# A change to a kernel

A Trainium2 kernel in raw Bass. Each change is traced through the code before it is run; then its result is given, and at the end why.

## The kernel

This version passes the check below. Parts that the changes do not touch are left out, as marked.

~~~python
import numpy as np
import concourse.bass as bass
from concourse import mybir
from concourse.alu_op_type import AluOpType as ALU
from contextlib import ExitStack
BATCH, FIELDS, DIM = 2048, 39, 16
MAPS = 128
HALF = MAPS // 2
ROWS = 128
GROUPS = BATCH // ROWS
CHAN = DIM // 2
COLS = ROWS * CHAN
BANK = 512
CHUNKS = 2 * GROUPS
SHIFTS = FIELDS // 2 + 1
PER0 = 3
N0 = -(-SHIFTS // PER0)
N1 = -(-FIELDS // 2)
TILES = N1 + N0 + N1
TRIPLE = FIELDS * PER0
PERIODS = 2
FLAT = FIELDS * DIM
TURNED = -(-FLAT // 128)
PIECE = 2
PIECES = N1 // PIECE
RING0 = 4
D1, D2, D3, DENSE = 272, 512, 256, 16
CTX = 64 + DENSE
PAIRED = range(0, N1)
SQUARED = range(N1, N1 + N0)
LAST = range(N1 + N0, TILES)
PLAN = "FVFPPPFPFFDPFDVFFPFV" "FFFFFFF" "FPFFFVPFDPVFDPPDFPFV"
SPLIT, ON_DVE = "VDP", "VD"
NP, NH = 8, 4
LATE = 2
RELU0_AT, RELU1_AT, RELU2_AT = N1 + N0 - 1 + 3, N1 - 1 + 2, 3
SUB, SUB_D = 3, 2
KEEP_AT = 30
SUM01_AT, SUM2_AT = 27, 14
TURN_AT, COPY_AT, WRITE_AT, GATHER_AT = 13, 15, 16, 20
TURN0_AT, COPY0_AT, WRITE0_AT, GATHER0_AT = 27, 28, 29, 28
GATHERED_AHEAD, SECOND_AT = 25, (1, 5, 9, 10, 10, 13, 14, 17, 19, 21, 21, 23, 25, 26)
EARLY_PIECES, FIRST_PARTS = ((0, 1), (2,)), 2
FIRST_AT = 46
BLOCKS = [range(FIELDS)[128 // DIM * q:128 // DIM * (q + 1)] for q in range(TURNED)]
OFFSET, AFTER = 3, 12
TOP_TILES, FEATS_TILES, FH_TILES = 4, 8, 12
CTX_AT = (3, 6, 8, 12, 14)
CAST_AT, W1L_AT, FEATS_AT = (36, 39), 38, 45
def layer_of(j):
    return 1 if j in PAIRED else 0 if j in SQUARED else 2
def rows_of(j):
    if j in SQUARED:
        return TRIPLE
    t = j if j in PAIRED else j - N1 - N0
    return HALF * min(2, FIELDS - 2 * t)
def shifts_of(u):
    return min(PER0, SHIFTS - PER0 * u)
def stacked(j):
    return PLAN[j] == "V" and rows_of(j) == HALF
def rank(j, kinds):
    return sum(PLAN[i] in kinds for i in range(j))
def slot(j, kinds, ring):
    short = -rank(TILES, kinds) % ring
    whole = rank(TILES, kinds) - short * (ring - 1)
    assert whole >= 0
    r = rank(j, kinds)
    return r % ring if r < whole else (r - whole) % (ring - 1)
WEIGHT_ORDER = [*PAIRED, *LAST, *SQUARED]
PLAIN = [j for j in WEIGHT_ORDER if PLAN[j] == "F"]
PARTED = [j for j in WEIGHT_ORDER if PLAN[j] in SPLIT]
SQUARED_ORDER = [j for j in SQUARED if PLAN[j] == "F"] + [j for j in SQUARED if PLAN[j] in SPLIT]
PLAIN0 = sum(PLAN[j] == "F" for j in SQUARED)
PARTED0 = N0 - PLAIN0
def weight_slot(j):
    return (PLAIN if PLAN[j] == "F" else PARTED).index(j)
def pairs():
    firsts, taken = [], set()
    for j in [*PAIRED[:-2], *LAST[:-2]]:
        if j not in taken and "D" not in PLAN[j:j + 2] and slot(j + 1, PLAN, NP) == slot(j, PLAN, NP) + 1:
            firsts.append(j)
            taken |= {j, j + 1}
    return firsts
def earlier(j, kinds, ring):
    for back, upto in ((0, j), (1, TILES)):
        for i in reversed(range(upto)):
            if PLAN[i] in kinds and slot(i, kinds, ring) == slot(j, kinds, ring):
                return back, i
def gather_slots(behind):
    free = [p for p in range(behind + 1, 2 * TILES) if PLAN[p % TILES] != "P"]
    among = [p for p in free if p % TILES in SQUARED]
    rest = [p for p in free if p % TILES not in SQUARED]
    need = FIELDS - len(among)
    return sorted(among + [rest[i * len(rest) // need] for i in range(need)])
GATHERS = gather_slots(GATHER_AT)
GATHERS0 = (28, 28, 29, 31, 32, 33, 36, 37, 38, 39, 44, 47, 48, 52, 54, 58, 61, 61, 61, 66, 67, 68, 68, 69, 70, 74, 74, 75,
            78, 80, 81, 85, 86, 89, 89, 91, 91, 91, 92)
DOUBLED = pairs()
FIRST_D = [next((j for j in of if PLAN[j] == "D"), None) for of in (PAIRED, LAST)]
assert all(PLAN[j] != "D" or j + SUB_D <= of[-1] for of in (PAIRED, LAST) for j in of)
class Turn:
    def __init__(self, loop, plus):
        self.loop, self.plus = loop, plus
        self.fixed, self.odd = loop is None, plus % 2
    def shift(self, n):
        return Turn(self.loop, self.plus + n)
    def number(self):
        return self.plus
    def real(self):
        return not self.fixed or 0 <= self.plus < CHUNKS
    def count(self, per, plus):
        return self.linear(2 * per, per * self.plus + plus)
    def group(self, per, plus):
        return self.linear(per, per * (self.plus // 2) + plus)
    def linear(self, per, plus):
        return plus if self.fixed else self.loop * per + plus
def turns(engine, emit, loops=GROUPS - 1):
    for j in range(TILES):
        emit(Turn(None, -1), j)
    for p in range(2 * TILES + OFFSET):
        emit(Turn(None, p // TILES), p % TILES)
    with engine.Fori(1, loops) as g:
        for p in range(OFFSET, OFFSET + 2 * TILES):
            emit(Turn(g, p // TILES), p % TILES)
    for p in range(2 * loops * TILES + OFFSET, CHUNKS * TILES + AFTER):
        emit(Turn(None, p // TILES), p % TILES)
def build(nc, a, out):
    f32, f32r, i32 = mybir.dt.float32, mybir.dt.float32r, mybir.dt.int32
    ACT, AX = mybir.ActivationFunctionType, mybir.AxisListType
    ALL = "FVDP"
    plan_f = PLAN.count("F")
    plan_r = TILES - plan_f
    x_periods = nc.dram_tensor("x_periods", (GROUPS, PERIODS, FLAT, ROWS), f32, kind="Internal").ap()
    kept = nc.dram_tensor("features", (GROUPS, 128, 2 * ROWS), f32, kind="Internal").ap()
    ctx = ExitStack()
    with ctx:
        def sb(name, shape, dt=f32):
            return ctx.enter_context(nc.sbuf_tensor(name, shape, dt))
        def ps(name, banks):
            return ctx.enter_context(nc.psum_tensor(name, [128, banks * BANK], f32))
        def sem(name):
            return ctx.enter_context(nc.semaphore(name))
        with nc.sbuf_tensor("spread_r", [128, N1, COLS], f32r) as spread_r:
# ... lines 144 to 146 left out
        w_high = sb("w_high", [128, plan_r, MAPS], f32r)
        w_low = sb("w_low", [128, plan_r, MAPS], f32r)
        ident = sb("ident", [128, 128])
# ... lines 150 to 154 left out
        landed = sb("landed", [ROWS, FIELDS, DIM])
        x = sb("x", [128, TURNED, ROWS])
        with nc.sbuf_tensor("shifted_r", [TRIPLE, RING0, COLS], f32r) as shifted_r, \
                nc.sbuf_tensor("x_thrice_r", [TRIPLE, COLS], f32r) as x_thrice_r:
# ... lines 159 to 165 left out
        with nc.sbuf_tensor("low", [128, NP, COLS], f32r) as low:
            pass
        prod = sb("prod", [128, NP, COLS])
        high = sb("high", [128, NH, COLS], f32r)
        zacc = [ps("zacc_a", 2), ps("zacc_b", 2)]
        maps1, maps2 = ps("maps1", 2), ps("maps2", 2)
        sides = [maps1, maps2]
        s_const = sem("s_const")
        s_parts = sem("s_parts")
        s_plain = sem("s_plain")
        s_w0 = sem("s_w0")
        s_cast = sem("s_cast")
        s_prep = sem("s_prep")
        s_first = sem("s_first")
        s_first_g = [sem(f"s_first_g{q}") for q in range(TURNED)]
        s_first_t = sem("s_first_t")
        s_first_x = sem("s_first_x")
        s_first_w = [sem(f"s_first_w{q}") for q in range(TURNED)]
        s_all = sem("s_all")
        s_ids = sem("s_ids")
        s_mark = sem("s_mark")
        s_gather = sem("s_gather")
        s_turned = sem("s_turned")
        s_x = sem("s_x")
        s_written = sem("s_written")
        s_thrice = sem("s_thrice")
        s_shifted = [sem(f"s_shifted{u}") for u in range(N0)]
        s_spread = [sem(f"s_spread{q}") for q in range(PIECES)]
        s_prod = sem("s_prod")
        s_square = sem("s_square")
        s_round = sem("s_round")
        s_lowv = sem("s_lowv")
# ... lines 198 to 223 left out
        def n_kind(turn, j, kinds):
            at_start = sum(PLAN[i] in kinds for i in SQUARED)
            if turn.fixed and turn.number() < 0:
                return rank(j, kinds) - rank(N1, kinds)
            if turn.fixed and turn.number() == CHUNKS - 1 and j in LAST:
                return turn.count(rank(TILES, kinds), rank(j, kinds))
            return turn.count(rank(TILES, kinds), at_start + rank(j, kinds))
        def low_done(turn, j):
            if PLAN[j] == "P":
                return s_lowp, n_kind(turn, j, "P") + 1
            return s_lowv, n_kind(turn, j, ON_DVE) + 1
        def made(turn, j):
            if PLAN[j] == "D":
                return zacc[(turn.odd + 1) % 2]
            return prod[:, slot(j, ALL, NP), :]
        def n_tile(turn, j, plus=0):
            if turn.fixed and turn.number() < 0:
                return j - N1 + plus
            missing = N0 - LATE if turn.fixed and turn.number() == CHUNKS - 1 and j in LAST else 0
            return turn.count(TILES, N0 + LATE + j - missing + plus)
        def n_late(turn, j):
            return n_tile(turn, j, LATE)
        def tail(of):
            split = [j for j in of if PLAN[j] in SPLIT]
            return split[-1] if split and split[-1] + LATE >= of[-1] else None
        def n_whole(turn, of):
            end = tail(of)
            extra = 1 + (0 if end is None else end + LATE - of[-1])
            return n_tile(turn, of[-1], extra)
        def step_back(turn, j, n):
            for _ in range(n):
                j -= 1
                if j < 0:
                    turn, j = turn.shift(-1), TILES - 1
                    if turn.fixed and turn.number() < 0:
                        return None
                if not has(turn, j):
                    return None
            return turn, j
        def n_prod(turn, j):
            return turn.count(2 * N1, j if j in PAIRED else j - N0)
        def n_square(turn, j):
            return turn.shift(1).count(N0, j - N1)
        def has(turn, j):
            if j in SQUARED:
                return turn.shift(1).real()
            return turn.real()
        def before(turn, j, kinds, ring):
            back, i = earlier(j, kinds, ring)
            then = turn.shift(-back) if back else turn
            if then.fixed and not has(then, i):
                return before(then, i, kinds, ring) if then.number() >= 0 or i in LAST else None
            return then, i
        staged = spread[:, :, :].rearrange("p t c -> p (t c)")
        parts_in = prod[:, 0:4, :].rearrange("p s c -> p (s c)")[:, 0:plan_r * MAPS].rearrange("p (t s) -> p t s", s=MAPS)
        w0_other = prod[0:TRIPLE, 4, 0:N0 * MAPS].rearrange("p (t s) -> p t s", s=MAPS)
        assert plan_r * MAPS <= 4 * COLS and N0 * MAPS <= COLS
        at = [0]
        staged_r = spread_r[:, :, :].rearrange("p t c -> p (t c)")
        def mlp(parts, n):
            at[0] += n
            assert at[0] <= N1 * COLS
            return staged[0:parts, at[0] - n:at[0]], staged_r[0:parts, at[0] - n:at[0]]
        def cut(views, shape):
            return [v.rearrange("p (t n) -> p t n", t=shape) for v in views]
        m_w1, m_w1l = cut(mlp(128, 2 * D2), 2)
        m_w1h = cut(mlp(128, 2 * D2), 2)[1]
        m_w2, m_w2l = cut(mlp(128, 4 * D3), 4)
        m_w2h = cut(mlp(128, 4 * D3), 4)[1]
        top_end = at[0]
        m_dense = shifted[0:DENSE, 0:2, :].rearrange("p s c -> p (s c)")
        m_ctx = shifted_r[0:CTX, 2:4, :].rearrange("p s c -> p (s c)")
        m_w1d, m_wc = x_thrice[0:DENSE, 0:D2], x_thrice_r[0:CTX, D2:2 * D2]
# ... lines 297 to 306 left out
        def mlp_bank(k):
            return zacc[k % 4 // 2][:, k % 2 * BANK:(k % 2 + 1) * BANK]
        PER = BANK // ROWS
        block = ctx.enter_context(nc.Block())
        def turned_in(n):
            return maps1 if n.fixed and n.number() == 2 else maps2
        def first_bank(q):
            return q % 2 * BANK
        PARTS = [(0, 3 * len(BLOCKS[0])), (3 * len(BLOCKS[0]), 4 * len(BLOCKS[0])), (4 * len(BLOCKS[0]), FIELDS)]
        def runs_of(shift, part):
            lo, hi = PARTS[part]
            runs = [(max(0, lo + FIELDS * k - shift), min(FIELDS, hi + FIELDS * k - shift)) for k in range(PERIODS)]
            return [run for run in runs if run[0] < run[1]]
        EXTRA_THRICE = 16 * sum(len(runs_of(FIELDS - s, part)) for s in range(PER0) for part in range(3)) - 16 * PER0
        EXTRA_SHIFTED = [16 * sum(len(runs_of(PER0 * u, part)) for part in range(3)) - 16 if u < RING0 else 0
                         for u in range(N0)]
        def chunk0(first, rows):
            flat = x_periods[0, :, :, :].rearrange("k (f d) b -> (k f) (d b)", d=DIM)
            return flat[first:first + rows, 0:COLS]
        def load_thrice0(engine, part):
            for s in range(PER0):
                for lo, hi in runs_of(FIELDS - s, part):
                    engine.dma_start(x_thrice[s + PER0 * lo:s + PER0 * (hi - 1) + 1:PER0, :], chunk0(FIELDS - s + lo, hi - lo)
                                     ).then_inc(s_thrice, 16)
        def load_shifted0(engine, u, part):
            for lo, hi in runs_of(PER0 * u, part):
                engine.dma_start(shifted[PER0 * lo:PER0 * hi, u, :], chunk0(PER0 * u + lo, hi - lo).unsqueeze(1)
                                 .to_broadcast([hi - lo, PER0, COLS])).then_inc(s_shifted[u], 16)
        def write_block(engine, q):
            rows = min(128, FLAT - 128 * q)
            for k in range(PERIODS):
                engine.dma_start(x_periods[0, k, 128 * q:128 * q + rows, :], x[0:rows, q, :]).then_inc(s_first_w[q], 16)
        @block.sync
        def _(sp):
            ids = a["ids"]
            sp.dma_start(rows_id[:, :], ids[0:ROWS, :]).then_inc(s_first, 16)
            sp.dma_start(all_ids[:, :, :], ids.rearrange("(g p) f -> p g f", p=ROWS)).then_inc(s_all, 16)
            sp.dma_start(ident[:, :], a["ident"]).then_inc(s_const, 16)
            sp.dma_start(parts_in[:, 0:plan_r - PARTED0, :], a["w_parted"]).then_inc(s_parts, 16)
            sp.dma_start(w_plain[0:TRIPLE, plan_f - PLAIN0:plan_f, :], a["w0_ab"][:, 0:PLAIN0, :]).then_inc(s_w0, 16)
            sp.dma_start(w0_other, a["w0_ba"]).then_inc(s_w0, 16)
            if PARTED0:
                sp.dma_start(parts_in[0:TRIPLE, plan_r - PARTED0:plan_r, :], a["w0_ab"][:, PLAIN0:N0, :]).then_inc(s_w0, 16)
            sp.dma_start(w_plain[:, 0:plan_f - PLAIN0, :], a["w_plain"]).then_inc(s_plain, 16)
            sp.dma_start(bias[:, :], a["bias"]).then_inc(s_const, 16)
            sp.dma_start(small[:, :], a["small"]).then_inc(s_const, 16)
            whole = (TURNED - 1) * 128
            def group_of(n):
                return n.group(1, 0)
            def write_x(n):
                sp.wait_ge(s_x, n.group(1, 1))
                for k in range(PERIODS):
                    to = x_periods[bass.ds(group_of(n), 1), k, :, :]
                    sp.dma_start(to[:, 0:whole, :].rearrange("g (q p) b -> (g p) q b", p=128), x[:, 0:TURNED - 1, :]
                                 ).then_inc(s_written, 16)
                    sp.dma_start(to[:, whole:FLAT, :].rearrange("g p b -> (g p) b"), x[0:FLAT - whole, TURNED - 1, :]
                                 ).then_inc(s_written, 16)
            def period(n, first, rows):
                flat = x_periods[bass.ds(group_of(n), 1), :, :, :].rearrange("g k (f d) b -> (g k f) (d b)", d=DIM)
                return flat[first:first + rows, n.odd * COLS:(n.odd + 1) * COLS]
            def load_shifted(n, u):
                if shifts_of(u) == PER0:
                    sp.dma_start(shifted[:, u % RING0, :], period(n, PER0 * u, FIELDS).unsqueeze(1).to_broadcast(
                        [FIELDS, PER0, COLS])).then_inc(s_shifted[u], 16)
                    return
                for s in range(shifts_of(u)):
                    sp.dma_start(shifted[s:TRIPLE - PER0 + s + 1:PER0, u % RING0, :], period(n, PER0 * u, FIELDS)
                                 ).then_inc(s_shifted[u], 16)
            def load_first(n):
                if not n.fixed or n.number() > 1:
                    sp.wait_ge(s_written, n.group(32 * PERIODS, 0))
                for s in range(PER0):
                    sp.dma_start(x_thrice[s:TRIPLE - PER0 + s + 1:PER0, :], period(n, FIELDS - s, FIELDS)
                                 ).then_inc(s_thrice, 16)
                for u in range(RING0):
                    load_shifted(n, u)
            def load_spread(n, q):
                for h in range(2):
                    first = h * FIELDS + 2 * PIECE * q + h
                    tiles = len(range(2 * PIECE * q + h, min(FIELDS, 2 * PIECE * (q + 1)), 2))
                    src = period(n, first, 2 * tiles - 1)[0:2 * tiles - 1:2, :]
                    sp.dma_start(spread[h * HALF:(h + 1) * HALF, PIECE * q:PIECE * q + tiles, :],
                                 src.unsqueeze(0).to_broadcast([HALF, tiles, COLS])).then_inc(s_spread[q], 16)
            for q in range(TURNED):
                sp.wait_ge(s_first_w[q], 16 * PERIODS)
# ... lines 392 to 398 left out
            def load_context():
                sp.wait_ge(s_square, CHUNKS * N0)
                sp.dma_start(m_dense, a["dense_t"]).then_inc(s_dense, 16)
                sp.dma_start(m_w1d, a["w_top1d"]).then_inc(s_dense, 16)
            def load_top():
                sp.dma_start(m_w1, a["w_top1"]).then_inc(s_mlp, 16)
                sp.dma_start(m_w2, a["w_top2"]).then_inc(s_mlp, 16)
            def load_features(n):
                sp.wait_ge(s_kept, 16 * PER * (n + 1))
                sp.dma_start(m_feats[:, PER * n:PER * (n + 1), :, :].rearrange("p g w b -> p g (w b)"),
                             kept[PER * n:PER * (n + 1), :, :].rearrange("g p c -> p g c")).then_inc(s_feats[n], 16)
# ... lines 410 to 445 left out
        def _(pool):
            tables = [a[f"tbl_{f}"] for f in range(FIELDS)]
            nc.gpsimd.memset(mark[:, :], 0.0).then_inc(s_mark, 1)
            def gather(first, last, of=None, rows=rows_id):
                for f in range(first, last):
                    nc.gpsimd.indirect_dma_start(
                        out=landed[:, f, :], out_offset=None, in_=tables[f],
                        in_offset=bass.IndirectOffsetOnAxis(ap=rows[:, f:f + 1], axis=0),
                    ).then_inc(of or s_gather, 16)
            def touch():
                nc.gpsimd.tensor_tensor(mark[:, 0:1], mark[:, 0:1], mark[:, 1:2], ALU.add).then_inc(s_mark, 1)
            def numbers(n, group):
                pool.wait_ge(s_turned, n.group(1, 0))
                pool.wait_ge(s_mark, n.group(2, -3))
                touch()
                nc.gpsimd.tensor_copy(rows_id[:, :], all_ids[:, bass.ds(group, 1), :].rearrange("p g f -> p (g f)")
                                      ).then_inc(s_ids, 1)
                pool.wait_ge(s_ids, n.group(1, -1))
                pool.wait_ge(s_mark, n.group(2, -2))
                touch()
            def low_part(turn, j):
                rows, at_ = rows_of(j), slot(j, ALL, NP)
                pool.wait_ge(s_round, n_kind(turn, j, SPLIT) + 1)
                nc.gpsimd.tensor_tensor(low[0:rows, at_, :], prod[0:rows, at_, :], high[0:rows, slot(j, SPLIT, NH), :],
                                        ALU.subtract).then_inc(s_lowp, 1)
            def gather_second(f):
                if f in BLOCKS[-1]:
                    pool.wait_ge(s_turned, 1)
                elif f % len(BLOCKS[0]) == 0:
                    pool.wait_ge(s_first_t, f // len(BLOCKS[0]) + 1)
                gather(f, f + 1, rows=all_ids[:, 1, :])
            def emit(turn, j):
                if turn.fixed and turn.number() == -1 and j == 0:
                    pool.wait_ge(s_first, 16)
                    for q, fields in enumerate(BLOCKS):
                        gather(fields[0], fields[-1] + 1, s_first_g[q])
                    pool.wait_ge(s_all, 16)
                    for f in range(GATHERED_AHEAD):
                        gather_second(f)
                if PLAN[j] == "P" and has(turn, j):
                    low_part(turn, j)
                if turn.fixed and turn.number() == 0 and j in SECOND_AT:
                    for n in range(SECOND_AT.index(j), SECOND_AT.index(j) + SECOND_AT.count(j)):
                        gather_second(GATHERED_AHEAD + n)
                if turn.fixed and turn.number() == CHUNKS - 2 and j == LAST[0]:
                    pool.wait_ge(s_square, CHUNKS * N0)
                    nc.gpsimd.memset(m_wc.bitcast(f32), 0.0)
                    nc.gpsimd.memset(m_ctx.bitcast(f32), 0.0).then_inc(s_gaps, 1)
                if turn.fixed and turn.number() == CHUNKS - 1 and j == W1L_AT:
                    pool.wait_ge(s_cast_top, 1)
                    nc.gpsimd.tensor_tensor(m_w1l, m_w1, m_w1h, ALU.subtract).then_inc(s_top, 1)
# ... lines 497 to 504 left out
                        gather(f, f + places.count(turn.odd * TILES + j))
            turns(pool, emit, GROUPS - 2)
            pool.wait_ge(s_lowv, n_kind(Turn(None, CHUNKS - 1), LAST[-1], ON_DVE) + 1)
            pool.wait_ge(s_cast_top, 2)
            nc.gpsimd.tensor_tensor(m_w2l, m_w2, m_w2h, ALU.subtract).then_inc(s_top, 1)
        @block.scalar
        def _(act):
            def copy_block(q):
                rows = min(128, FLAT - 128 * q)
                if q < TURNED - 1:
                    act.wait_ge(s_first_t, q + 1)
                else:
                    act.wait_ge(s_turned, 1)
                nc.scalar.activation(x[0:rows, q, :], maps2[0:rows, first_bank(q):first_bank(q) + ROWS], ACT.Copy
                                     ).then_inc(s_first_x if q < TURNED - 1 else s_x, 1)
            act.wait_ge(s_parts, 16)
            parts12 = plan_r - PARTED0
            nc.scalar.activation(w_high[:, 0:parts12, :], parts_in[:, 0:parts12, :], ACT.Copy).then_inc(s_cast, 1)
            for q in range(TURNED):
                copy_block(q)
                if q < TURNED - 1:
                    act.wait_ge(s_first_x, q + 1)
                else:
                    act.wait_ge(s_x, 1)
                write_block(act, q)
            if PARTED0:
                act.wait_ge(s_prep, 1)
                nc.scalar.activation(w_high[0:TRIPLE, parts12:plan_r, :], parts_in[0:TRIPLE, parts12:plan_r, :], ACT.Copy
                                     ).then_inc(s_cast, 1)
            act.wait_ge(s_first_w[-1], 16 * PERIODS)
            for u in range(RING0):
                load_shifted0(act, u, 2)
            def take(turn, layer):
                z = zacc[(turn.odd + {1: 0, 0: 1, 2: 0}[layer]) % 2]
                b = bias[:, layer:layer + 1]
                if layer == 2:
                    act.wait_ge(s_mm, n_whole(turn, LAST))
                    if not turn.fixed or turn.number() > 0:
                        act.wait_ge(s_sum2, turn.count(1, 0))
                    nc.scalar.activation(direct2[:, :], z[:, :], ACT.Relu, bias=b).then_inc(s_z2, 1)
                    return
                if layer == 0:
                    act.wait_ge(s_mm, n_whole(turn, SQUARED))
                    if turn.real():
                        act.wait_ge(s_prod, turn.count(2 * N1, N1))
                        act.wait_ge(s_sum01, turn.count(1, 1))
                    if turn.fixed and turn.number() == 0:
                        act.wait_ge(s_x, 2)
                    to, keep, s = maps1, HALF, s_z0
                else:
                    act.wait_ge(s_mm, n_whole(turn, PAIRED))
                    if not turn.fixed or turn.number() > 0:
                        act.wait_ge(s_prod, turn.count(2 * N1, 0))
                        act.wait_ge(s_sum01, turn.count(1, 0))
                    to, keep, s = maps2, 0, s_z1
                nc.scalar.activation(to[0:HALF, :], z[0:HALF, :], ACT.Relu, bias=b[0:HALF, :])
                nc.scalar.activation(to[HALF:128, :], z[0:HALF, :], ACT.Relu, bias=b[0:HALF, :])
                nc.scalar.activation(direct01[keep:keep + HALF, :], z[HALF:128, :], ACT.Relu,
                                     bias=b[HALF:128, :]).then_inc(s, 1)
# ... lines 564 to 575 left out
            def cast_context(step):
                if step == 0:
                    act.wait_ge(s_dense, 32)
                    act.wait_ge(s_gaps, 1)
                if step < 4:
                    at_, cols = 32 * (step % 2), slice(step // 2 * COLS, (step // 2 + 1) * COLS)
                    nc.scalar.activation(m_ctx[at_:at_ + DENSE, cols], m_dense[:, cols], ACT.Copy).then_inc(s_dense_c, 1)
                    return
                for at_ in (0, 64):
                    last = nc.scalar.activation(m_wc[at_:at_ + DENSE, :], m_w1d, ACT.Copy)
                last.then_inc(s_wc, 1)
            def cast_top(step):
                act.wait_ge(s_mlp, 16 * MLP_LOADS)
                act.wait_ge(s_prod, n_prod(Turn(None, CHUNKS - 1), LAST[TOP_TILES - 1]) + 1)
                to, of = ((m_w1h, m_w1), (m_w2h, m_w2))[step]
                nc.scalar.activation(to, of, ACT.Copy).then_inc(s_cast_top, 1)
            def high_features(n):
                act.wait_ge(s_feats[n], 16)
                act.wait_ge(s_prod, n_prod(Turn(None, CHUNKS - 1), LAST[FH_TILES - 1]) + 1)
                nc.scalar.activation(m_fh[:, PER * n:PER * (n + 1), :, :], m_feats[:, PER * n:PER * (n + 1), :, :],
                                     ACT.Copy).then_inc(s_fh, 1)
            def emit(turn, j):
                nxt, last = turn.shift(1), turn.shift(-1)
                if turn.fixed and turn.number() == -1 and j == 0:
                    act.wait_ge(s_const, 16 * CONSTS)
                if PLAN[j] in SPLIT and has(turn, j):
                    h, rows = slot(j, SPLIT, NH), rows_of(j)
# ... lines 603 to 627 left out
                if j == KEEP_AT and not turn.odd and turn.shift(-2).real():
                    done = turn.shift(-2)
                    act.wait_ge(s_feat, done.group(2, 2))
                    act.dma_start(kept[bass.ds(done.group(1, 0), 1), :, :].rearrange("g p c -> p (g c)"),
                                  feat[:, :, :].rearrange("p w b -> p (w b)")).then_inc(s_kept, 16)
            turns(act, emit)
            for k, (layer, n, m) in enumerate(MLP_STEPS):
                act.wait_ge(s_h, k + 1)
                bank = mlp_bank(k)
                if layer == 1:
                    i = n % 2 * 4 + m
                    nc.scalar.activation(m_h1[:, i, :], bank, ACT.Relu, bias=m_b1[:, m:m + 1]).then_inc(s_hc, 1)
                    act.wait_ge(s_hc, k + 1)
                    nc.scalar.activation(m_h1h[:, i, :], m_h1[:, i, :], ACT.Copy).then_inc(s_h1h, 1)
                    if m == 0 and n < 3:
                        high_features(n + 1)
                elif layer == 2:
                    nc.scalar.activation(m_h2[:, n % 2 * 2 + m, :], bank, ACT.Relu, bias=m_b2[:, m:m + 1]
                                         ).then_inc(s_hc, 1)
                else:
                    nc.scalar.activation(m_y[0:1, n * BANK:(n + 1) * BANK], bank[0:1, :], ACT.Copy
                                         ).then_inc(s_hc, 1)
        @block.vector
        def _(dve):
            nc.vector.memset(sums[:, :, :, :], 0.0)
            dve.wait_ge(s_first_g[-1], 16 * len(BLOCKS[-1]))
            dve.wait_ge(s_w0, 16 * (3 if PARTED0 else 2))
            squares = w_plain[0:TRIPLE, plan_f - PLAIN0:plan_f, :]
            done = nc.vector.tensor_tensor(squares, squares, w0_other[:, 0:PLAIN0, :], ALU.add)
            parts12 = plan_r - PARTED0
            if PARTED0:
                squares = parts_in[0:TRIPLE, parts12:plan_r, :]
                done = nc.vector.tensor_tensor(squares, squares, w0_other[:, PLAIN0:N0, :], ALU.add)
            done.then_inc(s_prep, 1)
            dve.wait_ge(s_cast, 1)
            nc.vector.tensor_tensor(w_low[:, 0:parts12, :], parts_in[:, 0:parts12, :], w_high[:, 0:parts12, :],
                                    ALU.subtract).then_inc(s_prep, 1)
            if PARTED0:
                dve.wait_ge(s_cast, 2)
                nc.vector.tensor_tensor(w_low[0:TRIPLE, parts12:plan_r, :], parts_in[0:TRIPLE, parts12:plan_r, :],
                                        w_high[0:TRIPLE, parts12:plan_r, :], ALU.subtract).then_inc(s_prep, 1)
            def low_part(turn, j):
                rows = rows_of(j)
                whole, top = made(turn, j)[0:rows, :], high[0:rows, slot(j, SPLIT, NH), :]
                dve.wait_ge(s_round, n_kind(turn, j, SPLIT) + 1)
                to = high[HALF:128, slot(j, SPLIT, NH), :] if stacked(j) else low[0:rows, slot(j, ALL, NP), :]
                nc.vector.tensor_tensor(to, whole, top, ALU.subtract).then_inc(s_lowv, 1)
            def product(turn, j):
                if j - 1 in DOUBLED:
# ... lines 677 to 680 left out
                for was in held:
                    if stacked(was[1]):
                        dve.wait_ge(*low_done(*was))
                held = [was for was in held if not stacked(was[1])]
                if held:
                    late = {was: 0 if PLAN[was[1]] == "F" else LATE for was in held}
                    was = max(held, key=lambda w: w[0].plus * TILES + w[1] + late[w])
                    dve.wait_ge(s_mm, n_tile(*was, late[was]) + 1)
                if j == FIRST_D[0] and (not turn.fixed or turn.number() > 0):
                    dve.wait_ge(s_z2, turn.count(1, 0))
                if j == FIRST_D[1] and turn.shift(1).real():
                    dve.wait_ge(s_z0, turn.count(1, 2))
                if PLAN[j] == "D" and j not in FIRST_D:
                    dve.wait_ge(s_lowv, n_kind(turn, max(i for i in range(j) if PLAN[i] == "D"), ON_DVE) + 1)
                if j in SQUARED:
                    u, nxt = j - N1, turn.shift(1)
                    if u == 0 and turn.fixed and turn.number() == -1:
                        dve.wait_ge(s_prep, 3 if PARTED0 else 2)
                    if u == 0:
                        dve.wait_ge(s_thrice, nxt.count(16 * PER0, 16 * PER0 + EXTRA_THRICE))
                    loads = 1 if shifts_of(u) == PER0 else shifts_of(u)
                    dve.wait_ge(s_shifted[u], nxt.count(16 * loads, 16 * loads + EXTRA_SHIFTED[u]))
                    nc.vector.tensor_tensor(to, shifted[0:rows, u % RING0, :], x_thrice[0:rows, :],
                                            ALU.mult).then_inc(s_square, 1)
                    return
                t = j if j in PAIRED else j - N1 - N0
                if j in PAIRED:
                    if t == 0:
                        dve.wait_ge(s_z0, turn.count(1, 1))
                    for i in range(t, t + count):
                        if i % PIECE == 0:
                            dve.wait_ge(s_spread[i // PIECE], turn.count(32, 32))
                elif t == 0:
                    dve.wait_ge(s_z1, turn.count(1, 1))
                maps = maps1 if j in PAIRED else maps2
                if count == 2:
# ... lines 717 to 720 left out
                    return
                nc.vector.tensor_tensor(to, spread[0:rows, t, :], maps[0:rows, :], ALU.mult).then_inc(s_prod, 1)
            def channel_sum(turn, which, step):
                src, ready, done = ((direct01, s_z1, s_sum01), (direct2, s_z2, s_sum2))[which]
                if step == 0:
                    dve.wait_ge(ready, turn.count(1, 1))
                    nc.vector.tensor_tensor(src[:, 0:COLS // 2], src[:, 0:COLS // 2], src[:, COLS // 2:COLS], ALU.add
                                            ).then_inc(s_half, 1)
                elif step == 1:
                    dve.wait_ge(s_half, turn.count(4, 2 * which + 1))
                    nc.vector.tensor_tensor(src[:, 0:2 * ROWS], src[:, 0:2 * ROWS], src[:, 2 * ROWS:4 * ROWS],
                                            ALU.add).then_inc(s_half, 1)
                else:
                    dve.wait_ge(s_half, turn.count(4, 2 * which + 2))
                    if not turn.odd and (not turn.fixed or turn.number() > 0):
                        dve.wait_ge(s_feat, turn.count(1, 0))
                    nc.vector.tensor_tensor(sums[:, which, turn.odd, :], src[:, 0:ROWS], src[:, ROWS:2 * ROWS],
                                            ALU.add).then_inc(done, 1)
            def feature(turn, which):
                dve.wait_ge((s_sum01, s_sum2)[which], turn.count(1, 1))
                if which == 0 and (not turn.fixed or turn.number() > 1):
                    dve.wait_ge(s_kept, turn.group(16, 0))
                nc.vector.tensor_tensor(feat[:, which, :],
                                        sums[:, which, 0, :], sums[:, which, 1, :], ALU.add).then_inc(s_feat, 1)
# ... lines 745 to 765 left out
            def low_context():
                dve.wait_ge(s_wc, 1)
                nc.vector.tensor_tensor(m_wc[32:32 + DENSE, :], m_w1d, m_wc[0:DENSE, :], ALU.subtract)
                dve.wait_ge(s_dense_c, 4)
                nc.vector.tensor_tensor(m_ctx[64:CTX, :], m_dense, m_ctx[0:DENSE, :], ALU.subtract).then_inc(s_ctx, 1)
            def low_features(n):
                dve.wait_ge(s_fh, n + 1)
                part = slice(PER * n, PER * (n + 1))
                nc.vector.tensor_tensor(m_fl[:, part, :, :], m_feats[:, part, :, :], m_fh[:, part, :, :],
                                        ALU.subtract).then_inc(s_fl, 1)
            turns(dve, emit)
            for n in range(4):
                for m in range(4):
                    dve.wait_ge(s_h1h, 4 * n + m + 1)
                    i = n % 2 * 4 + m
                    nc.vector.tensor_tensor(m_h1l[:, i, :], m_h1[:, i, :], m_h1h[:, i, :], ALU.subtract
# ... lines 782 to 785 left out
        def _(pe):
            def contract(turn, j):
# ... lines 788 to 792 left out
                if first and layer == 1:
                    pe.wait_ge(s_z0, turn.count(1, 1))
                    if not turn.fixed or turn.number() > 0:
                        pe.wait_ge(s_z1, turn.count(1, 0))
                if first and layer == 0 and turn.real():
                    if not turn.fixed or turn.number() > 0:
                        pe.wait_ge(s_z2, turn.count(1, 0))
                if first and layer == 2:
                    pe.wait_ge(s_z1, turn.count(1, 1))
                def mm(hf, w, x, start, stop):
                    return nc.tensor.matmul(z[:, hf * BANK:(hf + 1) * BANK], w, x[:, hf * BANK:(hf + 1) * BANK],
                                            start=start, stop=stop)
                if PLAN[j] == "F":
                    if j in SQUARED:
                        pe.wait_ge(s_square, n_square(turn, j) + 1)
                    else:
                        pe.wait_ge(s_prod, n_prod(turn, j) + 1)
                    x = prod[0:rows, slot(j, ALL, NP), :]
                    for hf in range(2):
                        done = mm(hf, w_plain[0:rows, weight_slot(j), :], x, first, last)
                else:
                    h, r = slot(j, SPLIT, NH), weight_slot(j)
                    if stacked(j):
                        return None
                    pe.wait_ge(s_round, n_kind(turn, j, SPLIT) + 1)
                    for hf in range(2):
                        mm(hf, w_low[0:rows, r, :], high[0:rows, h, :], first, False)
# ... lines 820 to 822 left out
            def contract_low(turn, j):
# ... lines 824 to 826 left out
                last = j == tail({1: PAIRED, 0: SQUARED, 2: LAST}[layer])
                pe.wait_ge(*low_done(turn, j))
                x = low[0:rows, slot(j, ALL, NP), :]
                if stacked(j):
                    rows, x = 2 * HALF, high[:, slot(j, SPLIT, NH), :]
                    for hf in range(2):
                        cols = slice(hf * BANK, (hf + 1) * BANK)
                        nc.tensor.matmul(z[:, cols], w_low[:, r, :], x[:, cols], start=False, stop=False)
                for hf in range(2):
                    cols = slice(hf * BANK, (hf + 1) * BANK)
                    done = nc.tensor.matmul(z[:, cols], w_high[0:rows, r, :], x[:, cols], start=False, stop=last)
                return done
            def turn_block(q, at_, maps=maps2):
                rows = min(128, FLAT - q * 128)
                flat = landed[:, :, :].rearrange("p f d -> p (f d)")
                return nc.tensor.transpose(maps[0:rows, at_:at_ + ROWS], flat[:, q * 128:q * 128 + rows],
                                           ident[:, :])
            def turn_first():
                for q in range(TURNED):
                    pe.wait_ge(s_first_g[q], 16 * len(BLOCKS[q]))
                    if q > 1:
                        pe.wait_ge(s_first_x, q - 1)
                    turn_block(q, first_bank(q)).then_inc(s_first_t if q < TURNED - 1 else s_turned, 1)
            def turn_x(n):
                pe.wait_ge(s_gather, n.group(16 * FIELDS, 0))
                if not n.fixed or n.number() > 2:
                    pe.wait_ge(s_prod, n.shift(-2).count(2 * N1, 0))
                maps = turned_in(n)
                nc.tensor.matmul(maps[:, 0:2], ident[:, :], ident[:, 0:2], start=True, stop=True)
                for q in range(TURNED):
                    done = turn_block(q, q * ROWS, maps)
                done.then_inc(s_turned, 1)
            def emit(turn, j):
                if turn.fixed and turn.number() == -1 and j == 0:
                    pe.wait_ge(s_const, 16 * CONSTS)
                    turn_first()
                if turn.fixed and turn.number() == -1 and j == N1:
                    pe.wait_ge(s_prep, 1 if PARTED0 == 0 else 3)
                if turn.fixed and turn.number() == 0 and j == 0:
                    pe.wait_ge(s_plain, 16)
                    pe.wait_ge(s_prep, 2)
                if has(turn, j):
                    done = contract(turn, j)
                    then = step_back(turn, j, LATE)
                    if then and PLAN[then[1]] in SPLIT:
                        done = contract_low(*then)
                    done.then_inc(s_mm, 1)
                if turn.fixed and (turn.number(), j) in (
                        (-1, SQUARED[-1]), (CHUNKS - 1, PAIRED[-1]), (CHUNKS - 1, TILES - 1)):
                    for i in range(j - LATE + 1, j + 1):
                        if PLAN[i] in SPLIT:
                            done = contract_low(turn, i)
                        else:
                            done = nc.tensor.matmul(zacc[1 if j in SQUARED else 0][0:2, 0:2], ident[0:2, 0:2], ident[0:2, 0:2],
                                                    start=True, stop=True)
                        done.then_inc(s_mm, 1)
                if j == (TURN0_AT if turn.fixed and turn.number() == 0 else TURN_AT) and not turn.odd and turn.shift(2).real():
                    turn_x(turn.shift(2))
            turns(pe, emit)
            for k, (layer, n, m) in enumerate(MLP_STEPS):
                if k >= 4:
                    pe.wait_ge(s_hc, k - 3)
                bank = mlp_bank(k)
                ms = slice(m * 128, (m + 1) * 128)
                if layer == 1:
                    if k == 2:
                        pe.wait_ge(s_z2, CHUNKS)
                    if m == 0:
                        pe.wait_ge(s_fl, n + 1)
                        pe.wait_ge(s_ctx, 1)
                    if k == 0:
                        pe.wait_ge(s_top, 1)
                    groups = slice(PER * n, PER * (n + 1))
                    nc.tensor.matmul(bank, m_wc[:, ms], m_ctx[:, n * BANK:(n + 1) * BANK], start=True, stop=False)
# ... lines 901 to 904 left out
                elif layer == 2:
                    if n == m == 0:
                        pe.wait_ge(s_top, 2)
                    for q in range(4):
                        i = n % 2 * 4 + q
                        if m == 0:
                            pe.wait_ge(s_h1l, 4 * n + q + 1)
                        nc.tensor.matmul(bank, m_w2l[:, q, ms], m_h1h[:, i, :], start=q == 0, stop=False)
                        nc.tensor.matmul(bank, m_w2h[:, q, ms], m_h1h[:, i, :], start=False, stop=False)
                        done = nc.tensor.matmul(bank, m_w2h[:, q, ms], m_h1l[:, i, :], start=False, stop=q == 3)
                else:
                    pe.wait_ge(s_hc, MLP_STEPS.index((2, n, 1)) + 1)
                    for q in range(2):
                        done = nc.tensor.matmul(bank[0:1, :], m_w3[:, q:q + 1], m_h2[:, n % 2 * 2 + q, :],
                                                start=q == 0, stop=q == 1)
                done.then_inc(s_h, 1)
CONSTS, MLP_LOADS = 3, 2
MLP_STEPS = [(layer, n, m) for layer, n in ((1, 0), (1, 1), (2, 0), (1, 2), (3, 0), (2, 1), (1, 3), (3, 1), (2, 2),
                                            (2, 3), (3, 2), (3, 3)) for m in range({1: 4, 2: 2, 3: 1}[layer])]
def laid_out(given):
    def take(name, dtype=np.float32):
        return np.asarray(given.pop(name), dtype)
    w0, flat = take("L0_rec_w0"), {1: take("L0_rec_w1").reshape(-1, MAPS), 2: take("L0_rec_w2").reshape(-1, MAPS)}
    def tile(j):
        t = j if j in PAIRED else j - LAST[0]
        rows = flat[layer_of(j)][128 * t:128 * t + rows_of(j)]
        return np.concatenate([rows, rows]) if stacked(j) else rows
    ab, ba = np.zeros((TRIPLE, N0, MAPS), np.float32), np.zeros((TRIPLE, N0, MAPS), np.float32)
    for n, j in enumerate(SQUARED_ORDER):
        u, i = j - N1, np.arange(FIELDS)
        for s in range(shifts_of(u)):
            f, g = (i - s) % FIELDS, (i + PER0 * u) % FIELDS
            ab[s::PER0, n] = w0[f, g]
            if (u, s) != (0, 0):
                ba[s::PER0, n] = w0[g, f]
    given["w0_ab"], given["w0_ba"] = ab, ba
    for name, tiles in (("w_plain", PLAIN), ("w_parted", PARTED)):
        given[name] = np.ascontiguousarray(np.stack([tile(j) for j in tiles if j not in SQUARED], axis=1))
    given["bias"] = np.stack([take(b) for b in ("L0_rec_b0", "L0_rec_b1", "L0_rec_b2")], axis=1)
    wt1, wt2 = take("W_top1"), take("W_top2")
    given["w_top1"] = np.stack([np.concatenate([wt1[HALF:MAPS], wt1[:HALF]]), wt1[MAPS:2 * MAPS]], axis=1)
    given["w_top1d"] = np.ascontiguousarray(wt1[2 * MAPS:])
    given["w_top2"] = np.ascontiguousarray(wt2.reshape(4, 128, D3).transpose(1, 0, 2))
    given["small"] = np.concatenate([take("W_top3").reshape(2, 128).T, take("b_top1").reshape(4, 128).T,
                                     take("b_top2").reshape(2, 128).T], axis=1)
    given["dense_t"] = np.ascontiguousarray(take("dense_ctx").T)
    given["ident"] = np.eye(128, dtype=np.float32)
    return given
def kernel(**inputs):
    import concourse.bacc as _bacc
    from concourse.bass_utils import run_bass_kernel_spmd as _run
    nc = _bacc.Bacc("TRN2", target_bir_lowering=False, num_devices=1)
    arrays, args = {}, {}
    given = laid_out({name: np.ascontiguousarray(x) for name, x in inputs.items()})
    for name, x in given.items():
        arrays[f"in_{name}"] = x
        args[name] = nc.dram_tensor(f"in_{name}", x.shape, mybir.dt.from_np(x.dtype), kind="ExternalInput").ap()
    out = nc.dram_tensor("out", (BATCH, 1), mybir.dt.float32, kind="ExternalOutput").ap()
    build(nc, args, out)
    return _run(nc, [arrays], core_ids=[0]).results[0]["out"]
~~~

## The check

Each version is built for the chip and then run in the instruction-level simulator with its race detector on. The run must end, and the outputs must be finite and agree with the reference within bounds. A version can fail by a data race, a semaphore race, a deadlock, NaN or inf, wrong values, a read of memory that it has not written, or a refusal by the build. The simulator fills memory that was never written with NaN and refuses most reads of bytes that still belong to an earlier tile. The race detector takes semaphore waits and drains, with what follows from them, as order. Queue order serves between TensorE's matmuls and transposes, except in the row-tile case below; on another engine it does not order a compute instruction's write after an earlier compute instruction's read, whatever the distance. It also counts as data races, when nothing orders them, two engines on one PSUM bank and 32-partition quadrant, reads included; two matmuls from different row tiles of one tiling mode into one bank and quadrant; and two Pool instructions in which different Q7 cores both read or both write the same 16 partitions, the cores being counted from each operand's start partition. A wait on an engine's compute instruction covers its earlier compute instructions. Most reads of SBUF or PSUM bytes last written under another tensor's name are refused, padding included.

## Change 1, to the kernel above

~~~diff
--- before.py
+++ after.py
@@ -43,6 +43,10 @@
 EARLY_PIECES, FIRST_PARTS = ((0, 1), (2,)), 2
 FIRST_AT = 46
 BLOCKS = [range(FIELDS)[128 // DIM * q:128 // DIM * (q + 1)] for q in range(TURNED)]
+FOUND = [{0: 8, 2: 10, 5: 8, 6: 8}, {12: 8}, {16: 8, 17: 8, 19: 8, 21: 10, 23: 10}, {25: 8, 28: 8, 31: 8}, {34: 8, 38: 8}]
+FOUND_ORDER = [f for block in FOUND for f in block]
+FOUND_ROWS, HOT, TEN_AT = 125, 5, 8
+HOT_AT = 6
 OFFSET, AFTER = 3, 12
 TOP_TILES, FEATS_TILES, FH_TILES = 4, 8, 12
 CTX_AT = (3, 6, 8, 12, 14)
@@ -72,6 +76,10 @@
 SQUARED_ORDER = [j for j in SQUARED if PLAN[j] == "F"] + [j for j in SQUARED if PLAN[j] in SPLIT]
 PLAIN0 = sum(PLAN[j] == "F" for j in SQUARED)
 PARTED0 = N0 - PLAIN0
+def found(q):
+    return sum(len(block) for block in FOUND[:q + 1])
+def parts_of(f):
+    return next(block[f] for block in FOUND if f in block)
 def weight_slot(j):
     return (PLAIN if PLAN[j] == "F" else PARTED).index(j)
 def pairs():
@@ -179,6 +187,11 @@
         s_first = sem("s_first")
         s_first_g = [sem(f"s_first_g{q}") for q in range(TURNED)]
         s_first_t = sem("s_first_t")
+        s_numbers = sem("s_numbers")
+        s_table = [sem(f"s_table{f}") for f in FOUND_ORDER]
+        s_hot = sem("s_hot")
+        s_hit = sem("s_hit")
+        s_found = sem("s_found")
         s_first_x = sem("s_first_x")
         s_first_w = [sem(f"s_first_w{q}") for q in range(TURNED)]
         s_all = sem("s_all")
@@ -278,6 +291,23 @@
         parts_in = prod[:, 0:4, :].rearrange("p s c -> p (s c)")[:, 0:plan_r * MAPS].rearrange("p (t s) -> p t s", s=MAPS)
         w0_other = prod[0:TRIPLE, 4, 0:N0 * MAPS].rearrange("p (t s) -> p t s", s=MAPS)
         assert plan_r * MAPS <= 4 * COLS and N0 * MAPS <= COLS
+        hot_at = HOT_AT * COLS
+        sought = staged[0:FOUND_ROWS, hot_at:hot_at + len(FOUND_ORDER) * ROWS].bitcast(i32).rearrange("p (n b) -> p n b", b=ROWS)
+        hot_at += len(FOUND_ORDER) * ROWS
+        row_no = staged[0:FOUND_ROWS, hot_at:hot_at + TEN_AT + 10].bitcast(i32)
+        hot_at += TEN_AT + 10
+        kept_rows = {}
+        for f in FOUND_ORDER:
+            kept_rows[f] = staged[0:FOUND_ROWS, hot_at:hot_at + parts_of(f) * DIM].rearrange("p (c d) -> p c d", d=DIM)
+            hot_at += parts_of(f) * DIM
+        hot = [staged[0:FOUND_ROWS, hot_at + 10 * ROWS * i:hot_at + 10 * ROWS * (i + 1)] for i in range(HOT)]
+        assert hot_at + 10 * ROWS * HOT <= N1 * COLS
+        def hot_of(f):
+            c = parts_of(f)
+            return hot[FOUND_ORDER.index(f) % HOT][:, 0:c * ROWS].rearrange("p (c b) -> p c b", b=ROWS)
+        def hit_of(f):
+            n = FOUND_ORDER.index(f)
+            return maps1[:, n * DIM:(n + 1) * DIM]
         at = [0]
         staged_r = spread_r[:, :, :].rearrange("p t c -> p (t c)")
         def mlp(parts, n):
@@ -340,13 +370,16 @@
         def _(sp):
             ids = a["ids"]
             sp.dma_start(rows_id[:, :], ids[0:ROWS, :]).then_inc(s_first, 16)
+            sp.dma_start(sought, a["ids_first"].unsqueeze(0).to_broadcast([FOUND_ROWS, len(FOUND_ORDER), ROWS])
+                         ).then_inc(s_numbers, 16)
+            sp.dma_start(row_no, a["row_no"]).then_inc(s_numbers, 16)
+            sp.dma_start(ident[:, :], a["ident"]).then_inc(s_const, 16)
             sp.dma_start(all_ids[:, :, :], ids.rearrange("(g p) f -> p g f", p=ROWS)).then_inc(s_all, 16)
-            sp.dma_start(ident[:, :], a["ident"]).then_inc(s_const, 16)
-            sp.dma_start(parts_in[:, 0:plan_r - PARTED0, :], a["w_parted"]).then_inc(s_parts, 16)
             sp.dma_start(w_plain[0:TRIPLE, plan_f - PLAIN0:plan_f, :], a["w0_ab"][:, 0:PLAIN0, :]).then_inc(s_w0, 16)
             sp.dma_start(w0_other, a["w0_ba"]).then_inc(s_w0, 16)
             if PARTED0:
                 sp.dma_start(parts_in[0:TRIPLE, plan_r - PARTED0:plan_r, :], a["w0_ab"][:, PLAIN0:N0, :]).then_inc(s_w0, 16)
+            sp.dma_start(parts_in[:, 0:plan_r - PARTED0, :], a["w_parted"]).then_inc(s_parts, 16)
             sp.dma_start(w_plain[:, 0:plan_f - PLAIN0, :], a["w_plain"]).then_inc(s_plain, 16)
             sp.dma_start(bias[:, :], a["bias"]).then_inc(s_const, 16)
             sp.dma_start(small[:, :], a["small"]).then_inc(s_const, 16)
@@ -478,7 +511,9 @@
                 if turn.fixed and turn.number() == -1 and j == 0:
                     pool.wait_ge(s_first, 16)
                     for q, fields in enumerate(BLOCKS):
-                        gather(fields[0], fields[-1] + 1, s_first_g[q])
+                        for f in fields:
+                            if f not in FOUND[q]:
+                                gather(f, f + 1, s_first_g[q])
                     pool.wait_ge(s_all, 16)
                     for f in range(GATHERED_AHEAD):
                         gather_second(f)
@@ -517,10 +552,18 @@
                     act.wait_ge(s_turned, 1)
                 nc.scalar.activation(x[0:rows, q, :], maps2[0:rows, first_bank(q):first_bank(q) + ROWS], ACT.Copy
                                      ).then_inc(s_first_x if q < TURNED - 1 else s_x, 1)
-            act.wait_ge(s_parts, 16)
+            def copy_found(f):
+                act.wait_ge(s_hit, FOUND_ORDER.index(f) + 1)
+                nc.scalar.activation(landed[:, f, :], hit_of(f), ACT.Copy).then_inc(s_found, 1)
+            for n, f in enumerate(FOUND_ORDER):
+                act.dma_start(kept_rows[f], a[f"tbl_{f}"].rearrange("(p c) d -> p c d", c=parts_of(f))).then_inc(s_table[n], 16)
             parts12 = plan_r - PARTED0
-            nc.scalar.activation(w_high[:, 0:parts12, :], parts_in[:, 0:parts12, :], ACT.Copy).then_inc(s_cast, 1)
             for q in range(TURNED):
+                for f in FOUND[q]:
+                    copy_found(f)
+                if q == 2:
+                    act.wait_ge(s_parts, 16)
+                    nc.scalar.activation(w_high[:, 0:parts12, :], parts_in[:, 0:parts12, :], ACT.Copy).then_inc(s_cast, 1)
                 copy_block(q)
                 if q < TURNED - 1:
                     act.wait_ge(s_first_x, q + 1)
@@ -650,7 +693,15 @@
         @block.vector
         def _(dve):
             nc.vector.memset(sums[:, :, :, :], 0.0)
-            dve.wait_ge(s_first_g[-1], 16 * len(BLOCKS[-1]))
+            dve.wait_ge(s_numbers, 32)
+            for n, f in enumerate(FOUND_ORDER):
+                c = parts_of(f)
+                ten = TEN_AT if c == 10 else 0
+                if n >= HOT:
+                    dve.wait_ge(s_hit, n - HOT + 1)
+                nc.vector.tensor_tensor(hot_of(f), sought[:, n, :].unsqueeze(1).to_broadcast([FOUND_ROWS, c, ROWS]),
+                                        row_no[:, ten:ten + c].unsqueeze(2).to_broadcast([FOUND_ROWS, c, ROWS]),
+                                        ALU.is_equal).then_inc(s_hot, 1)
             dve.wait_ge(s_w0, 16 * (3 if PARTED0 else 2))
             squares = w_plain[0:TRIPLE, plan_f - PLAIN0:plan_f, :]
             done = nc.vector.tensor_tensor(squares, squares, w0_other[:, 0:PLAIN0, :], ALU.add)
@@ -841,9 +892,19 @@
                 flat = landed[:, :, :].rearrange("p f d -> p (f d)")
                 return nc.tensor.transpose(maps[0:rows, at_:at_ + ROWS], flat[:, q * 128:q * 128 + rows],
                                            ident[:, :])
+            def find(f):
+                n, c = FOUND_ORDER.index(f), parts_of(f)
+                pe.wait_ge(s_table[n], 16)
+                pe.wait_ge(s_hot, n + 1)
+                for i in range(c):
+                    done = nc.tensor.matmul(hit_of(f), hot_of(f)[:, i, :], kept_rows[f][:, i, :], start=i == 0, stop=i == c - 1)
+                done.then_inc(s_hit, 1)
             def turn_first():
                 for q in range(TURNED):
-                    pe.wait_ge(s_first_g[q], 16 * len(BLOCKS[q]))
+                    for f in FOUND[q]:
+                        find(f)
+                    pe.wait_ge(s_first_g[q], 16 * (len(BLOCKS[q]) - len(FOUND[q])))
+                    pe.wait_ge(s_found, found(q))
                     if q > 1:
                         pe.wait_ge(s_first_x, q - 1)
                     turn_block(q, first_bank(q)).then_inc(s_first_t if q < TURNED - 1 else s_turned, 1)
@@ -922,6 +983,9 @@
 MLP_STEPS = [(layer, n, m) for layer, n in ((1, 0), (1, 1), (2, 0), (1, 2), (3, 0), (2, 1), (1, 3), (3, 1), (2, 2),
                                             (2, 3), (3, 2), (3, 3)) for m in range({1: 4, 2: 2, 3: 1}[layer])]
 def laid_out(given):
+    ids = np.asarray(given["ids"])
+    given["ids_first"] = np.ascontiguousarray(ids[0:ROWS, FOUND_ORDER].T)
+    given["row_no"] = np.concatenate([np.arange(FOUND_ROWS * c, dtype=np.int32).reshape(FOUND_ROWS, c) for c in (8, 10)], axis=1)
     def take(name, dtype=np.float32):
         return np.asarray(given.pop(name), dtype)
     w0, flat = take("L0_rec_w0"), {1: take("L0_rec_w1").reshape(-1, MAPS), 2: take("L0_rec_w2").reshape(-1, MAPS)}
~~~

### Trace

1. The diff, hunk by hunk.
   - Constants `FOUND`, `FOUND_ORDER`, `FOUND_ROWS = 125`, `HOT = 5`, `TEN_AT = 8` and `HOT_AT = 6`, with the helpers `found` and `parts_of`.
   - Semaphores: `s_numbers`, one `s_table` per found field, `s_hot`, `s_hit`, `s_found`.
   - Views of `staged` (the bytes of `spread`): `sought`, `row_no`, `kept_rows`, `hot`. `hit_of` lies in `maps1`.
   - sync: two new loads on `s_numbers`; the `ident` load moves up and the `w_parted` load moves down.
   - Pool: the found fields are dropped from the first gather.
   - ACT: table loads, `copy_found`, and the `w_high` cast moved to `q == 2`.
   - DVE: the wait on `s_first_g[-1]` is removed and 15 `is_equal` products are added.
   - PE: `find`, and new counts in `turn_first`.
   - Host: `ids_first` and `row_no`.

2. Counts. `FOUND` holds 4, 1, 5, 3 and 2 fields, so 15 in all, and `found(q)` gives 4, 5, 10, 13, 15. Every key lies in its own block: 0, 2, 5, 6 in 0..7; 12 in 8..15; 16 to 23 in the third; 25, 28, 31 in the fourth; 34, 38 in 32..38. The first-gather waits become 16 times 4, 7, 3, 5 and 5. Pool's `if f not in FOUND[q]` issues exactly those numbers.

3. Space inside `staged`.
   - `hot_at` starts at 6 * 1024 = 6144, and `sought` adds 15 * 128 = 1920, giving 8064.
   - `row_no` adds 18, giving 8082.
   - The parts sum to 34 + 8 + 44 + 24 + 16 = 126, so `kept_rows` adds 2016, giving 10098.
   - The five hot buffers add 6400, giving 16498.
   - The assert compares that with 20 * 1024 = 20480 and holds. The region covers spread tiles 6 to 16.

4. Can a spread load overwrite the region too early? `EARLY_PIECES` names pieces 0, 1 and 2, which are tiles 0 to 5, below 6144. Sync's other loads follow its loop `sp.wait_ge(s_first_w[q], 16 * PERIODS)`, whose inner lines are partly left out. The write of block 4 needs its transpose, which follows `pe.wait_ge(s_found, 15)`, so every find has finished by that point. For loads placed after the whole loop that is an order; any load hidden inside it cannot be judged.

5. Who writes the new inputs first? `sought` and `row_no` are loaded on `s_numbers`, 16 each, and DVE waits for 32, the full sum of both. This avoids the partial-count trap: the Trainium skill's page "DMA: Bandwidth & Descriptors" says only full counts show that data has landed. Each `kept_rows[f]` has its own semaphore and `find` waits 16 on it. The views come from `spread`, `sought` and `row_no` through `bitcast`, so the bytes keep that name.

6. Operands of the comparison. Both inputs start at partition 0, with shape [125, c, 128] through broadcasts. Values are below 125 * 10 = 1250, exact in fp32, and the output is fp32 0 or 1. `row_no[:, 0:8]` serves c = 8 and `row_no[:, 8:18]` serves c = 10. Partition p holds rows p*c to p*c + c - 1, matching `"(p c) d -> p c d"`. The table heights are not printed, so their fit to 1000 and 1250 rows stays unjudged.

7. The hot ring. For n = 0 to 4 there is no wait. At n = 5, slot 0 is rewritten after `s_hit >= 1`, hence after find 0. At n = 14, slot 4 is rewritten after `s_hit >= 10`, which covers find 9. The first read in `find` waits for `s_hot >= n + 1`. This ring is ordered.

8. Matmul shape. lhsT is [125, 128], rhs is [125, 16], and the output is `maps1[:, n*16:(n+1)*16]`. The last field ends at column 240, so all 15 results lie in the first 512-column bank of `maps1`. Groups run one after another on PE. A later `start` clears the bank's bits but not its data, so finished results remain readable.

9. Question: what separates ACT's read of one result from PE's write of the next in that bank? ACT does `act.wait_ge(s_hit, n + 1)` and then reads `hit_of(f)`, raising `s_found`. PE's block 0 runs `find(0)`, `find(2)`, `find(5)`, `find(6)` and only then `pe.wait_ge(s_found, found(q))`.
   - Field 0: `find(0)` raises `s_hit` to 1. ACT may now read `maps1[:, 0:16]`.
   - Field 2: PE waits only for `s_table[1] >= 16` and `s_hot >= 2`, then writes `maps1[:, 16:32]` on all 128 partitions.

10. Can either wait carry ACT's read along indirectly? `s_table[1]` belongs to a table DMA that ACT issues before its first `copy_found`. `s_hot >= 2` comes from DVE's n = 1, which has no `s_hit` wait and no `s_found` wait. Nothing orders ACT's read of field 0 against PE's write of field 2. The columns are disjoint, but bank and all four quadrants coincide. The Trainium skill's PSUM page states that a collision is a matter of bank and quadrant, not address, and that semaphores must guard it that way. The check counts this pair as a data race.

11. A middle and a late trip agree. In block 2 PE runs finds n = 5 to 9, with `s_found >= 10` only after the last. DVE's n = 6 waits for `s_hit >= 2`, which comes from PE itself and not from ACT. In block 4, find 14 writes columns 224 to 240 while ACT may read 208 to 224. Across blocks the `s_found` wait does close the gap: find 4 follows `s_found >= 4`.

12. Is there a deadlock? ACT copies the block's found fields, then waits for the transpose; PE needs those copies and `s_first_x >= q - 1`. At q = 2 it needs 1, already given after block 0. The cast at `q == 2` waits on `s_parts`, raised by a sync load with no dependence on ACT. DVE reaches `s_cast` after all its hot products, which wait only for finds. With `PLAN` all F over `SQUARED`, `PARTED0 = 0`. No cycle appears here.

13. Reuse of `landed`. `gather_second` waits for `s_first_t` at the start of each block, or `s_turned` for the last, and those transposes follow `s_found`. ACT's copies and the second gathers are therefore ordered. The wait removed from DVE guarded Pool's first gathers, whose `landed` bytes the new DVE products do not touch.

14. Weighing: step 9 stands on fully printed lines and holds on any timing for a detector that uses waits as order. It is met in the opening block, before any numeric result. The unseen table sizes and spread loads are only possibilities. The forecast is a PSUM bank race between PE's next `find` and ACT's `copy_found`.

Verdict before the run: it fails with a data race (chance of passing: 5 in 100).

### Result

The version failed with a data race.

~~~text
PsumBankConflict: PSUM bank conflict (core 0): Activation READ(maps1) and the earlier PE WRITE(maps1) both use PSUM bank 4, partitions 0-31, and nothing orders them: the earlier instruction is PE instruction #17 and engine Activation is only synchronized with PE instructions through #8.
Prior Instruction I-3759 :  PE Matmult out=[dt.float32@maps1_set+16:[[1024, 128], [1, 16]]] in=[dt.float32@spread_set+8338:[[20480, 125], [1, 16]], dt.float32@spread_set+12402:[[20480, 125], [1, 128]]] start_tensor_calc=False stop_tensor_calc=False tile_size=(128, 128) tile_position=(0, 0) 
Current Instruction I-1526 : ACT Activation wait:S[s_hit]>=1 out=[dt.float32@landed_set:[[624, 128], [1, 16]]] in=[dt.float32@maps1_set:[[1024, 128], [1, 16]], 0, 1, 0] func=ActivationFunctionType.Copy  update:S[s_found]++1
~~~

## Trying a fix

Steps 9 and 10 found this fault: Activation instruction I-1526 reads `maps1` after `s_hit` >= 1, which reaches PE #8, while PE #17, part 8 of field 2, writes `maps1`+16 in bank 4. The repair tried here keeps `find` out of a bank whose copy is pending.

~~~diff
--- before.py
+++ after.py
@@ -308,5 +308,6 @@
         def hit_of(f):
             n = FOUND_ORDER.index(f)
-            return maps1[:, n * DIM:(n + 1) * DIM]
+            first = n % 2 * BANK + n // 2 * DIM
+            return maps1[:, first:first + DIM]
         at = [0]
         staged_r = spread_r[:, :, :].rearrange("p t c -> p (t c)")
@@ -897,4 +898,6 @@
                 pe.wait_ge(s_table[n], 16)
                 pe.wait_ge(s_hot, n + 1)
+                if n >= 2:
+                    pe.wait_ge(s_found, n - 1)
                 for i in range(c):
                     done = nc.tensor.matmul(hit_of(f), hot_of(f)[:, i, :], kept_rows[f][:, i, :], start=i == 0, stop=i == c - 1)
~~~

Find n uses bank n % 2 of `maps1`, and from n = 2 it waits for copy n - 2, the last reader of that bank. Find n + 1 may run beside copy n in the other bank. Eight results end at column 128. Copies wait only for their own find and for earlier blocks, so the new wait closes no cycle. The left-out spread loads and the table heights remain the risk, and they probably hold. Chance of passing: 86 in 100.

The patched version passed the check.

The pass confirms the two banks together with the new wait; neither hunk was tested alone, and the patched version was not run on a chip. The patch cures the fault and keeps all 15 finds. It gives up the freedom of PE to run more than one find past a pending copy. Keeping the single bank and waiting for `s_found` >= n would also do, but would end the overlap of each find with the previous copy.

## Why change 1 failed

Two engines on one PSUM bank and quadrant conflict whatever columns they use, by the check and the Trainium skill's PSUM page. Before the change Pool gathered straight into `landed`; the opening transposes alternated banks of `maps2` and, from the third on, waited for `s_first_x`.

A chip would be harmed if the accesses overlapped: the PSUM page gives `PSUM_COLLISION` and wrong data for a TensorE write against a ScalarE read.

The trace in hindsight. The forecast was right. Steps 9 and 10 decided it.

One false statement, harmless. Step 12 says the hot products "wait only for finds"; `dve.wait_ge(s_numbers, 32)` also precedes them.

The recounted figures hold: 126 parts, 16498 columns, `s_found` targets 4, 5, 10, 13, 15.

Step 4 rested partly on left-out sync lines and step 6 on unprinted table heights. The failure alone settles neither; the patched version keeps both layouts and passed the simulator check. Step 11's later pairs within a block were not reported, but by the printed lines they are the same fault. The patch covers them too: it puts neighbouring finds in different banks and orders each find after the copies of earlier finds in its own bank.

To carry over. When small matmul results are packed into one PSUM bank and another engine copies them out one at a time, without waiting for the matmuls that follow, check that each next matmul either targets another bank or 32-partition quadrant or waits for the previous copy, and that a matmul into a reused bank and quadrant waits for the last copy out of it; disjoint columns do not separate them.
